# A change to a kernel

A Trainium2 kernel in Tile. Each change is traced through the code before it is run; then its result is given, and at the end why.

## The inputs

The reference program's inputs, by name, type and shape:

~~~text
x: float32 [3125, 256]
src: int32 [103125]
dst: int32 [103125]
edge_attr_16: float32 [103125, 16]
edge_attr_4: float32 [103125, 4]
L0_gnn_Wp: float32 [256, 256]
L0_gnn_a_src: float32 [1, 8, 32]
L0_gnn_a_trg: float32 [1, 8, 32]
L0_gnn_Wskip: float32 [256, 256]
L0_gnn_bias: float32 [256]
L0_mix_Wqkv: float32 [256, 768]
L0_mix_Wproj: float32 [256, 256]
L0_mix_bproj: float32 [256]
L0_mix_ln_g: float32 [256]
L0_mix_ln_b: float32 [256]
L0_mix_Wg1: float32 [256, 64]
L0_mix_bg1: float32 [64]
L0_mix_Wg2: float32 [64, 256]
L0_mix_bg2: float32 [256]
L0_ffn_gamma: float32 [256]
L0_ffn_beta: float32 [256]
L0_ffn_Wr: float32 [256, 8]
L0_ffn_br: float32 [8]
L0_ffn_W1: float32 [8, 256, 512]
L0_ffn_b1: float32 [8, 512]
L0_ffn_W2: float32 [8, 512, 256]
L0_ffn_b2: float32 [8, 256]
L1_gnn_W1: float32 [4, 64, 256]
L1_gnn_a1: float32 [4, 128]
L1_gnn_W2: float32 [256, 256]
L1_gnn_a2: float32 [512]
L1_mix_Wq: float32 [256, 256]
L1_mix_Wk: float32 [256, 256]
L1_mix_Wv: float32 [256, 256]
L1_mix_Wm: float32 [256, 256]
L1_mix_W1: float32 [512, 512]
L1_mix_W2: float32 [512, 256]
L1_mix_g1: float32 [256]
L1_mix_b1: float32 [256]
L1_mix_g2: float32 [256]
L1_mix_b2: float32 [256]
L1_ffn_sW1: float32 [256, 256]
L1_ffn_sb1: float32 [256]
L1_ffn_sW2: float32 [256, 128]
L1_ffn_sb2: float32 [128]
L1_ffn_sW3: float32 [128, 256]
L1_ffn_sb3: float32 [256]
L1_ffn_eW1: float32 [4, 256, 128]
L1_ffn_eb1: float32 [4, 128]
L1_ffn_eW2: float32 [4, 128, 64]
L1_ffn_eb2: float32 [4, 64]
L1_ffn_eW3: float32 [4, 64, 256]
L1_ffn_eb3: float32 [4, 256]
L1_ffn_gW: float32 [256, 4]
L1_ffn_gb: float32 [4]
L2_gnn_W: float32 [256, 256]
L2_gnn_att_src: float32 [4, 64]
L2_gnn_att_dst: float32 [4, 64]
L2_gnn_bias: float32 [256]
L2_gnn_gamma: float32 [256]
L2_gnn_beta: float32 [256]
L2_mix_Wq: float32 [256, 256]
L2_mix_Wkv: float32 [512, 256]
L2_mix_Wproj: float32 [256, 256]
L2_mix_bproj: float32 [256]
L2_ffn_Wr: float32 [256, 8]
L2_ffn_br: float32 [8]
L2_ffn_W1: float32 [8, 256, 256]
L2_ffn_b1: float32 [8, 256]
L2_ffn_g1: float32 [8, 256]
L2_ffn_be1: float32 [8, 256]
L2_ffn_m1: float32 [8, 256]
L2_ffn_v1: float32 [8, 256]
L2_ffn_W2: float32 [8, 256, 256]
L2_ffn_b2: float32 [8, 256]
L2_ffn_g2: float32 [8, 256]
L2_ffn_be2: float32 [8, 256]
L2_ffn_m2: float32 [8, 256]
L2_ffn_v2: float32 [8, 256]
L2_ffn_Wo: float32 [8, 256, 256]
L2_ffn_bo: float32 [8, 256]
L3_gnn_W_n: float32 [256, 256]
L3_gnn_attn_l: float32 [8, 32, 4]
L3_gnn_attn_r: float32 [8, 32, 4]
L3_gnn_attn_m: float32 [8, 16, 4]
L3_mix_kln_weight: float32 [8, 1, 32]
L3_mix_kln_bias: float32 [8, 1, 32]
L3_mix_vln_weight: float32 [8, 1, 32]
L3_mix_vln_bias: float32 [8, 1, 32]
L3_ffn_W1: float32 [256, 1024]
L3_ffn_b1: float32 [1024]
L3_ffn_Wg: float32 [1024, 8]
L3_ffn_bg: float32 [8]
L3_ffn_Wd: float32 [8, 1024, 256]
L3_ffn_bd: float32 [8, 256]
~~~

## The kernel

This version passes the check below. Parts that the changes do not touch are left out, as marked.

~~~python
from contextlib import ExitStack
from itertools import chain
import numpy as np
import concourse.bacc as bacc
import concourse.bass as bass
import concourse.tile as tile
from concourse import mybir
from concourse.bass_utils import run_bass_kernel_spmd
F32 = mybir.dt.float32
BF16 = mybir.dt.bfloat16
I32 = mybir.dt.int32
I16 = mybir.dt.int16
U8 = mybir.dt.uint8
AF = mybir.ActivationFunctionType
OP = mybir.AluOpType
AX = mybir.AxisListType
PSUM = bass.MemoryType.PSUM
DRAM = bass.MemoryType.DRAM
P = 128
N = 3125
TP = 125
NT = N // TP
C = 256
KC = C // P
# ... lines 25 to 32 left out
NS = -(-N // P)
# ... lines 34 to 50 left out
GROUPS = [(0, 4), (4, 4), (8, 4), (12, 4), (16, 3), (19, 3), (22, 3)]
def dview(ap, offset, dims):
    return bass.AP(tensor=ap.tensor, offset=ap.offset + offset, ap=[list(d) for d in dims])
class Net:
# ... lines 55 to 59 left out
        self.dram = ctx.enter_context(tc.tile_pool(name="dram", bufs=1, space=DRAM))
        self.norms = ctx.enter_context(tc.tile_pool(name="norms", bufs=7))
# ... lines 62 to 64 left out
        self.ident = c.tile([P, P], F32, name="ident")
        nc.vector.tensor_scalar(self.ident, d, 0.0, None, op0=OP.is_equal)
# ... lines 67 to 76 left out
        self.eps5 = c.tile([P, 1], F32, name="eps5")
# ... lines 78 to 195 left out
        self.has = c.tile([TP, NT], F32, name="has")
# ... lines 197 to 253 left out
    def transposed(self, psum, out, src, scale=None, shift=None, groups=GROUPS):
        nc = self.nc
        for i, (t0, nt) in enumerate(groups):
            for k in range(KC):
                p = psum.tile([P, 4, TP], F32, name="p_tr")
                for t in range(nt):
                    nc.tensor.transpose(p[:, t, :], src[:, t0 + t, k * P:(k + 1) * P], self.ident[:TP, :TP])
                o = out[:, k, t0 * TP:(t0 + nt) * TP]
                q = p[:, :nt, :].rearrange("p t n -> p (t n)")
                if scale is not None:
                    nc.vector.tensor_scalar(o, q, scale[:, k:k + 1], shift[:, k:k + 1], op0=OP.mult, op1=OP.add)
                elif (i + k) % 2:
                    nc.vector.tensor_copy(o, q)
                else:
                    nc.scalar.activation(o, q, AF.Copy)
    def weight(self, pool, name, rows=C):
# ... lines 270 to 275 left out
    def gnn_loads(self, pool, name, EC, wt=None):
        nc = self.nc
        w = pool.tile([P, KC, C + 2 * EC], F32, name="gw_" + name)
        nc.sync.dma_start(w[:, :, :C], self.ins[name + "_w"].rearrange("(k p) f -> p k f", p=P))
        wt = pool.tile([P, KC, C], F32, name="gwt_" + name) if wt is None else wt
        nc.scalar.dma_start(wt, self.ins[name + "_wt"].rearrange("(k p) f -> p k f", p=P))
        a = pool.tile([P, KC, 2 * EC], F32, name="ga_" + name)
        nc.sync.dma_start(a, self.ins[name + "_a"].rearrange("(k p) f -> p k f", p=P))
        return w, wt, a
    def gnn_products(self, loaded, psum, EC, tag):
        nc = self.nc
        w, wt, a = loaded
        for m in range(KC):
            p = psum.tile([P, 512], F32, name=tag)[:, :2 * EC]
            for k in range(KC):
                nc.tensor.matmul(p, wt[:, k, m * P:(m + 1) * P], a[:, k, :], start=(k == 0), stop=(k == KC - 1))
            nc.vector.tensor_copy(w[:, m, C:], p)
        return w
# ... lines 294 to 326 left out
        with tc.tile_pool(name="zero", bufs=1) as c:
# ... lines 328 to 336 left out
    def gnn_edges(self, name, H, EC, slope, masked=False):
# ... lines 338 to 436 left out
    def gnn_gather(self, att, sums, carry, H, eps=None, loop_slope=None):
# ... lines 438 to 520 left out
    def vec(self, pool, name, rows=C):
# ... lines 522 to 539 left out
    def experts(self, pool, name, E, rows, queues=None):
# ... lines 541 to 549 left out
    def moments(self, src, group):
        nc = self.nc
        t0, nt = group
        mv = self.norms.tile([TP, 4, 2], F32, name="mv")
        for t in range(nt):
            st = self.norms.tile([TP, nc.vector.BN_STATS_DIM], F32, name="bn_st")
            nc.vector.bn_stats(st, src[:, t0 + t, :])
            nc.vector.bn_aggr(mv[:, t, :], st)
        return mv
    def normed(self, out, src, group, mv):
        nc = self.nc
        t0, nt = group
        rstd = self.norms.tile([TP, 4], F32, name="rstd")
# ... lines 563 to 570 left out
        t0, nt = group
        mv = w.tile([TP, 4, 2], F32, name="mv")
# ... lines 573 to 576 left out
        rstd = w.tile([TP, 4], F32, name="rstd")
# ... lines 578 to 584 left out
        _, n, E = v.shape
# ... lines 586 to 590 left out
        one = pool.tile([TP, n, E], F32, name="one_" + tag)
# ... lines 592 to 599 left out
        _, n, E = v.shape
# ... lines 601 to 607 left out
        w1 = pool.tile([TP, n], F32, name="w1")
        nc.vector.tensor_scalar(w1, w2, 1.0, None, op0=OP.add)
# ... lines 610 to 619 left out
        _, n, E = v.shape
# ... lines 621 to 628 left out
        _, n, E = p.shape
# ... lines 630 to 646 left out
        _, n, E = wf.shape
# ... lines 648 to 655 left out
    def mm(self, p, pairs):
        for i, (a, b) in enumerate(pairs):
            self.nc.tensor.matmul(p, a, b, start=(i == 0), stop=(i == len(pairs) - 1))
# ... lines 659 to 680 left out
            gate = c.tile([P, KC, N], F32, name="gate")
# ... lines 682 to 698 left out
            inv = c.tile([P, KC], F32, name="inv")
# ... lines 700 to 751 left out
        bias = c.tile([P, C], F32, name="bias_row")
# ... lines 753 to 757 left out
        wskip, bias = weights
        for t in range(t0, t0 + nt):
            p = ps.tile([P, 4, P], F32, name="p_o").rearrange("p a b -> p (a b)")[:TP, :C]
# ... lines 761 to 768 left out
        w1 = self.experts(c, "L0_ffn_W1", E, C)
# ... lines 770 to 804 left out
    def keys_values(self, c, w, x, xn, xT, wkv, work, add=lambda i: None):
        nc, tc = self.nc, self.tc
        kv = c.tile([P, KC, P + 4], F32, name="kv")
        with tc.tile_pool(name="la1", bufs=1, space=PSUM) as ps1, tc.tile_pool(name="la4", bufs=3, space=PSUM) as ps, \
                tc.tile_pool(name="lat", bufs=2, space=PSUM) as pst:
# ... lines 810 to 842 left out
        qs = []
# ... lines 844 to 851 left out
        rows = w.tile([TP, 4, C], F32, name="msg_row", bufs=1)
# ... lines 853 to 872 left out
        wkv = c.tile([P, KC, 2 * C], F32, name="wkv")
# ... lines 874 to 876 left out
    def mix1(self, x, xn, xT, work=iter(()), results=None, wkv=None):
# ... lines 878 to 928 left out
            def ask(i):
                asked[i] = self.queries(w, ps, xT, wq, *GROUPS[i])
# ... lines 931 to 975 left out
    def elu(self, w, att, t0=0, nt=NT):
# ... lines 977 to 980 left out
    def elu_parts(self, w, att):
        nc = self.nc
        es = {}
        def scaled(t, p, inv):
# ... lines 985 to 994 left out
        def finish(t):
            nc.vector.scalar_tensor_tensor(att[:, t, :], es.pop(t), 1.0, att[:, t, :], op0=OP.min, op1=OP.add)
        return scaled, finish
    def elu_turned(self, minus, xT, att, t0, nt, ps):
        nc = self.nc
        half = nt // 2
        for a, na in ((t0, half), (t0 + half, nt - half)):
            for k in range(KC):
                p = ps.tile([P, 512], F32, name="p_o")
                for t in range(na):
                    nc.tensor.transpose(p[:, t * TP:(t + 1) * TP], att[:, a + t, k * P:(k + 1) * P], self.ident[:TP, :TP])
                nc.scalar.activation(xT[:, k, a * TP:(a + na) * TP], p[:, :na * TP], AF.Identity, bias=minus, scale=1.0)
                yield
    def ffn1_weights(self, c):
        nc = self.nc
        E = 4
        s1, s2, s3 = (self.weight(c, f"L1_ffn_sW{i}", rows=r) for i, r in ((1, 256), (2, 256), (3, 128)))
        sb1, sb2 = self.vec(c, "L1_ffn_sb1"), self.vec(c, "L1_ffn_sb2", rows=P)
        e1 = self.experts(c, "L1_ffn_eW1", E, C)
        e2 = self.experts(c, "L1_ffn_eW2", E, P)
        eb1 = self.vecs(c, "L1_ffn_eb1", E, P)
        e3 = c.tile([P, E // 2, C], F32, name="e3")
        nc.scalar.dma_start(e3, self.ins["L1_ffn_eW3"].rearrange("(j i) p f -> (i p) j f", i=2))
        eb2 = c.tile([P, E // 2], F32, name="eb2")
        with nc.allow_non_contiguous_dma("256 words"):
            nc.scalar.dma_start(eb2, dview(self.ins["L1_ffn_eb2"], 0, [[1, P], [P, E // 2]]))
        b3 = c.tile([E + 1, C], F32, name="b3")
        nc.sync.dma_start(b3[:E], self.ins["L1_ffn_eb3"])
        nc.sync.dma_start(b3[E:], dview(self.ins["L1_ffn_sb3"], 0, [[0, 1], [1, C]]))
        own = c.tile([E + 1, E // 2, 2, 64], F32, name="own")
        nc.gpsimd.iota(own, pattern=[[2, E // 2], [1, 2], [0, 64]], base=0, channel_multiplier=-1, allow_small_or_imprecise_dtypes=True)
        nc.vector.tensor_scalar(own, own, 0.0, None, op0=OP.is_equal)
# ... lines 1027 to 1033 stand in the diff
            c = s.enter_context(tc.tile_pool(name="f1", bufs=1))
            w = s.enter_context(tc.tile_pool(name="f1w", bufs=2))
            wr = s.enter_context(tc.tile_pool(name="f1r", bufs=3))
            ps = s.enter_context(tc.tile_pool(name="f1p", bufs=2, space=PSUM))
            s1, s2, s3, sb1, sb2, e1, e2, e3, eb1, eb2, b3, own, gw, gb = weights
            wfs, h1s, h2s, turns, hs, pairs = ({} for _ in range(6))
            def span(i):
# ... lines 1041 to 1047 stand in the diff
                wfs[i] = wr.tile([TP, nt, E + 1], F32, name="wf_1")
                nc.vector.memset(wfs[i][:, :, E:], 1.0)
                nc.vector.tensor_copy(wfs[i][:, :, :E], wf)
            def turn(i):
                n, _ = span(i)
                p = ps.tile([P, 512], F32, name="p_tr")[:E + 1]
                for t in range(GROUPS[i][1]):
                    nc.tensor.transpose(p[:, t * TP:(t + 1) * TP], wfs[i][:, t, :], self.ident[:TP, :TP])
                turns[i] = wr.tile([E + 1, 512], F32, name="wf_t")
                nc.scalar.activation(turns[i][:, :n], p[:, :n], AF.Copy)
            def shared1(i):
                n, cs = span(i)
                h1s[i] = w.tile([P, KC, 512], F32, name="h1")
                for m in range(KC):
                    p = ps.tile([P, 512], F32, name="p_tr")
                    self.mm(p[:, :n], [(s1[:, k, m * P:(m + 1) * P], xT[:, k, cs]) for k in range(KC)])
                    nc.scalar.activation(h1s[i][:, m, :n], p[:, :n], AF.Relu, bias=sb1[:, m:m + 1], scale=1.0)
            def shared2(i):
                n, _ = span(i)
                h1 = h1s.pop(i)
# ... lines 1068 to 1070 left out
                nc.scalar.activation(h2s[i][:, :n], p[:, :n], AF.Relu, bias=sb2[:, 0:1], scale=1.0)
            def first(i, j):
                n, cs = span(i)
                for e in (2 * j, 2 * j + 1):
                    p = ps.tile([P, 512], F32, name="p_tr")
                    self.mm(p[:, :n], [(e1[:, e, k, :], xT[:, k, cs]) for k in range(KC)])
                    hs[i, e] = w.tile([P, 512], F32, name="h1e")
                    nc.scalar.activation(hs[i, e][:, :n], p[:, :n], AF.Relu, bias=eb1[:, e, :], scale=1.0)
            def second(i, j):
                n, _ = span(i)
# ... lines 1081 to 1083 left out
                for u in range(2):
                    nc.tensor.matmul(p[64 * u:64 * u + 64, :n], e2[:, 2 * j + u, 0, :], hs.pop((i, 2 * j + u))[:, :n], start=True, stop=True)
                pair = pairs[i, j] = w.tile([P, 512], F32, name=f"pair{j}")
                nc.scalar.activation(pair[:, :n], p[:, :n], AF.Relu, bias=eb2[:, j:j + 1], scale=1.0)
                nc.vector.tensor_mul(pair[:, :n], pair[:, :n], g[:, :n])
            def third(i, a, b):
                t0, nt = GROUPS[i]
                for t in range(a, min(b, nt)):
                    ts = slice(t * TP, (t + 1) * TP)
                    q = ps.tile([TP, C], F32, name="p_y")
# ... lines 1094 to 1100 stand in the diff
            with tc.manual_schedule(engines={mybir.EngineType.PE}):
                columns(0)
                gate(0)
                for i in range(len(GROUPS) + 1):
# ... lines 1105 to 1109 left out
    def gnn2_out(self, x, xn, att, weights, t0=0, nt=NT):
        nc = self.nc
        for b in range(t0, t0 + nt, 2):
            n = min(2, t0 + nt - b)
            bias, gamma, beta = (r[:, None, :].to_broadcast([TP, n, C]) for r in weights)
# ... lines 1115 to 1118 left out
            mv = self.moments(a, (0, n))
            yield
            self.normed(a, a, (0, n), mv)
# ... lines 1122 to 1136 left out
    def gnn2_blocks(self, x, xn, att, weights, t0, nt):
        nc = self.nc
        for b in range(t0, t0 + nt, 3 if nt == 6 else 4):
# ... lines 1140 to 1145 left out
            mv = self.moments(a, (0, n))
            yield
            rstd = self.norms.tile([TP, 4], F32, name="rstd")
# ... lines 1149 to 1159 left out
    def mix2(self, x, xn, xT, work=iter(()), last=None):
        nc, tc = self.nc, self.tc
        with ExitStack() as s:
            c = s.enter_context(tc.tile_pool(name="m2", bufs=1))
            w = s.enter_context(tc.tile_pool(name="m2w", bufs=2))
            wq, wkv, wproj = (self.weight(c, "L2_mix_" + n) for n in ("Wq", "Wkv", "Wproj"))
# ... lines 1166 to 1199 left out
        nc.scalar.activation(var, var, AF.Sqrt, bias=eps, scale=1.0)
# ... lines 1201 to 1214 left out
        w1, w2, wo = ws
# ... lines 1216 to 1220 left out
        t0, nt = GROUPS[0]
        self.layernorm(xn, x, GROUPS[0])
        for k in range(KC):
            p = ps.tile([P, 4, TP], F32, name="p_o")
# ... lines 1225 to 1227 left out
    def ffn2(self, x, xn, xT, weights, tail=None, between=None):
        nc, tc = self.nc, self.tc
        E = 8
        with ExitStack() as s:
            w = s.enter_context(tc.tile_pool(name="f2w", bufs=2, reuse_waits="tile"))
            ws = s.enter_context(tc.tile_pool(name="f2r", bufs=3, reuse_waits="tile"))
# ... lines 1234 to 1251 left out
            def first(i, e):
                t0, nt = GROUPS[i]
                mid[i, e] = layer(i, e, 0, [xT[:, k, t0 * TP:(t0 + nt) * TP] for k in range(KC)])
# ... lines 1255 to 1315 left out
        H, D = 8, 32
# ... lines 1317 to 1320 left out
        whole = p_kv.rearrange("p m f -> p (m f)")
        nc.tensor.matmul(whole, zero[:, :P], zero, start=True, stop=False)
        for t0, nt in GROUPS:
# ... lines 1324 to 1369 left out
        for t0 in range(0, NT, 2):
# ... lines 1371 to 1383 left out
        w1 = self.weight(c, "L3_ffn_W1")
# ... lines 1385 to 1422 left out
        with self.tc.tile_pool(name="xt_p", bufs=4, space=PSUM) as ps:
            self.transposed(ps, xT, xn)
    def attend(self, name, xT, H, EC, slope, masked=False):
        self.gnn_nodes(name, xT, H, EC)
        return self.gnn_edges(name, H, EC, slope, masked)
class Dense(Net):
# ... lines 1429 to 1538 left out
    def begin(self, pool, x, xn, xT):
        nc, tc = self.nc, self.tc
        self.ctx_d = self.dram.tile([P, KC * (P + 1)], F32, name="ctx_d")
        with ExitStack() as s:
            c = s.enter_context(tc.tile_pool(name="c0", bufs=1))
            w = s.enter_context(tc.tile_pool(name="c0w", bufs=2))
            pst = s.enter_context(tc.tile_pool(name="c0t", bufs=2, space=PSUM))
# ... lines 1546 to 1567 left out
        wkv = c.tile([P, KC, 2 * C], F32, name=name)
# ... lines 1569 to 1589 left out
        with self.tc.tile_pool(name="foldp", bufs=1, space=PSUM) as ps1:
# ... lines 1591 to 1602 left out
        inv = c.tile([P, KC], F32, name="inv")
# ... lines 1604 to 1618 left out
    def columns(self, t):
        return max(0, t * TP * 33 // P - MARGIN), min(NE, -(-(t + 1) * TP * 33 // P) + MARGIN)
    def counts(self, pieces, later):
# ... lines 1622 to 1624 left out
        B = 10
        with ExitStack() as s:
# ... lines 1627 to 1629 left out
            wf = s.enter_context(tc.tile_pool(name="cntf", bufs=1))
# ... lines 1631 to 1731 left out
                gate = w.tile([P, KC, 512], F32, name="gate")
# ... lines 1733 to 1749 left out
    def nodes(self, c, name, H):
        HW = C + H
        return (c.tile([P, NS, HW + 31], F32, name="zs"), c.tile([P, NS, H], F32, name="bar"),
                self.dram.tile([H, N], F32, name="q_" + name))
    def logs(self, c, name, H):
        return c.tile([P, 2, NS, H], F32, name="log_s"), self.dram.tile([H, N], F32, name="log_" + name)
    def node_pieces(self, nodes, name, xT, H, slope, w, ps, logs=None, bias=None, gw=None):
        nc = self.nc
        zs, bar, q_d = nodes
        D = C // H
        HW = H * (D + 1)
        if gw is None:
            gw = self.gnn_weight(w, ps, name, H, "p_a")
# ... lines 1763 to 1768 left out
        for t0, nt in GROUPS:
# ... lines 1770 to 1776 left out
                e = w.tile([P, KC, 512], F32, name="gate")[:H, 0, :nt * TP]
# ... lines 1778 to 1780 left out
            while at < NS and min((at + 1) * P, N) <= (t0 + nt) * TP:
# ... lines 1782 to 1784 left out
                self.mm(p[:n], [(xT[:, k, t * P:t * P + n], gw[:, k, :C + H]) for k in range(KC)])
                zh = zs[:n, t, :HW].rearrange("p (h d) -> p h d", h=H)
                ph = p[:n, :C].rearrange("p (h d) -> p h d", h=H)
                if bias is None:
                    nc.scalar.activation(zh[:, :, :D], ph, AF.Copy)
# ... lines 1790 to 1792 left out
                yield t0 + nt + (4 if at < NS and min((at + 1) * P, N) > (t0 + nt) * TP else 0)
        nc.scalar.activation(bar, es, AF.Exp, scale=slope - 1.0)
        if logs:
            nc.gpsimd.tensor_copy(logs[0][:, 0], es)
            nc.gpsimd.tensor_scalar(logs[0][:, 1], es, slope - 1.0, None, op0=OP.mult)
        nc.scalar.activation(es, es, AF.Exp)
        nc.vector.tensor_scalar(es, es, 2.0 ** -30, None, op0=OP.mult)
        yield
        for h in range(H):
            zh = zs[:, :, h * (D + 1):(h + 1) * (D + 1)]
            nc.vector.tensor_mul(zh[:, :, :D], zh[:, :, :D], es[:, :, h:h + 1].to_broadcast([P, NS, D]))
# ... lines 1804 to 1815 stand in the diff
            work = self.node_pieces(nodes, name, xT, H, slope, w, ps, bias=bias, gw=gw)
            mix(work)
            for _ in work:
                pass
        return nodes
    def weigh(self, w, q, bar, a, n, K, width=875):
        pt = w.tile([P, width], F32, name="pt")
        self.nc.vector.scalar_tensor_tensor(pt[:K, :n], q, bar, a[:K, :n], op0=OP.max, op1=OP.mult)
        return pt
    def count_tile(self, w, t, d0, n, loops, width=875):
        nc = self.nc
        K = min(P, N - t * P)
        a = w.tile([P, width], U8, name="a")
        nc.sync.dma_start(a[:K, :n], self.count_d[t, :K, d0:d0 + n])
        if loops:
            lo, hi = max(t * P, d0), min(t * P + K, d0 + n)
            if lo < hi:
                nc.vector.tensor_add(a[:K, lo - d0:hi - d0], a[:K, lo - d0:hi - d0], self.ident[:K, lo - t * P:hi - t * P])
        return a, K
    def dense_pairs(self, att, nodes, then):
        nc, tc = self.nc, self.tc
        H, D = 8, 32
        W = D + 1
        zs, bar, q_d, log_s, log_d = nodes
        ENGINES = {mybir.EngineType.PE, mybir.EngineType.DVE, mybir.EngineType.Activation, mybir.EngineType.Pool, mybir.EngineType.SP}
        with ExitStack() as s:
            def room(name, bufs, **kw):
                return s.enter_context(tc.tile_pool(name=name, bufs=bufs, reuse_waits="tile", **kw))
            wq, wa, wp, wo, we = room("daq", 2), room("daa", 5), room("dap", 5), room("dao", 2), room("dae", 2)
            in_loop = s.enter_context(ExitStack())
            ps_q, ps_n, ps_f, ps_t = (in_loop.enter_context(tc.tile_pool(name=n, bufs=bufs, space=PSUM, reuse_waits="tile"))
                                      for n, bufs in (("dapq", 1), ("dapn", 2), ("dapf", 3), ("dapt", 1)))
            turns, ends = [], []
            M = 4
# ... lines 1850 to 1858 left out
            def turned(o, k, wait, write):
                for _ in range(wait):
                    yield
                p = ps_t.tile([P, 4, P], F32, name="p_o")[:TP]
# ... lines 1863 to 1866 left out
                inv = wo.tile([TP, 4, 2], F32, name="inv")[:, :k]
# ... lines 1868 to 1877 left out
            def near_rows(u):
                c, h = near[u]
                qs[u] = wq.tile([P, nq], F32, name="q_head")
# ... lines 1881 to 1888 left out
                pt = pts[n] = wp.tile([P, 2, M * TP], F32, name="pt")
# ... lines 1890 to 1933 left out
            def far_sums(m):
                u, t = divmod(m, NS)
                K = min(P, N - t * P)
# ... lines 1937 to 1952 left out
            qs, counts, pts, here, accs, logs, fars, far_pts, far_accs = ({} for _ in range(9))
            with tc.manual_schedule(engines=ENGINES):
# ... lines 1955 to 1963 left out
                for n in range(NN + 1):
# ... lines 1965 to 1971 left out
                    if m <= NF and n >= 4 * m:
                        if m < NF:
# ... lines 1974 to 1976 left out
                            v, k = divmod(m, NS)
                            if k == NS - 1 and v + 1 < H // 2:
# ... lines 1979 to 1986 left out
                while turns or ends:
                    piece()
                in_loop.close()
                last = s.enter_context(tc.tile_pool(name="dapl", bufs=8, space=PSUM, reuse_waits="tile"))
# ... lines 1991 to 2006 stand in the diff
                for t in range(nt + bool(finish)):
                    if t < nt:
                        b, at = divmod(t, half)
                        p = ps.tile([P, 512], F32, name="p_o")[:TP, :3 * P].rearrange("p (i f) -> p i f", i=3)
                        for i, o in enumerate(os):
                            nc.tensor.transpose(p[:, i, :], o[:, b, at * TP:(at + 1) * TP], self.ident)
                    if t and finish:
                        finish(t0 + t - 1)
                    yield
                    if t < nt:
                        inv = wo.tile([TP, 4], F32, name="inv", bufs=2)
                        nc.vector.tensor_scalar(inv, p[:, 2, :].rearrange("p (i j) -> p i j", j=32)[:, :, 0], 1e-30, None, op0=OP.max)
                        nc.vector.reciprocal(inv, inv)
                        scaled(t0 + t, p, inv)
# ... lines 2021 to 2023 left out
            def ask(c, i0):
                t0, nt = chunks[c]
                d0, n = t0 * TP, nt * TP
                for i in range(i0, i0 + 2):
# ... lines 2028 to 2034 stand in the diff
                for c, (t0, nt) in enumerate(chunks):
                    d0, n = t0 * TP, nt * TP
                    half = (nt + 1) // 2
                    banks = [(0, half * TP), (half * TP, n)]
                    qs = queries.pop(t0)
                    acc = [ps1.tile([P, 2, 512], F32, name=f"acc{i}") for i in range(3)]
                    for t in range(NS):
                        a, K = self.count_tile(wa, t, d0, n, loops)
                        pts = [self.weigh(wp, qs[i][:K, :n], bar[:K, t, i:i + 1], a, n, K) for i in range(4)]
                        st = dict(start=(t == 0), stop=(t == NS - 1))
                        for i0 in (0, 2):
                            for b, (b0, b1) in enumerate(banks):
                                for i in range(i0, i0 + 2):
                                    for f in (0, 32):
                                        r = 64 * (i % 2) + f
                                        nc.tensor.matmul(acc[i // 2][r:r + 32, b, :b1 - b0], zs[:K, t, i * W + f:i * W + f + 32],
                                                         pts[i][:K, b0:b1], **st)
                        for b, (b0, b1) in enumerate(banks):
                            for i in range(4):
                                z = i * W + D
                                nc.tensor.matmul(acc[2][32 * i:32 * i + 32, b, :b1 - b0],
# ... lines 2056 to 2061 stand in the diff
                    if t0 + nt < NT:
                        ask(c + 1, 2)
                    os = []
                    for i, p in enumerate(acc):
                        o = wo.tile([P, 2, 512], F32, name=f"o{i}")
                        for b, (b0, b1) in enumerate(banks):
                            nc.scalar.activation(o[:, b, :b1 - b0], p[:, b, :b1 - b0], AF.Copy)
                        os.append(o)
# ... lines 2070 to 2075 stand in the diff
                    pass
                work = then(t0, nt, ps)
                if early:
# ... lines 2079 to 2110 stand in the diff
        src = c.tile([P, NE], I32, name="src_i")
        nc.sync.dma_start(src, ins["src_t"])
        dst = c.tile([P, NE], F32, name="dst_f")
        attn_m = c.tile([P, EC], F32, name="attn_m")
        for q in range(4):
            nc.sync.dma_start(attn_m[32 * q:32 * q + 16, :], ins["L3_gnn_attn_m"])
        gw = c.tile([P, KC, C + 2 * EC], F32, name="gw3")
        with ExitStack() as s:
# ... lines 2119 to 2123 left out
            nc.gpsimd.tensor_copy(gw, self.gnn_weight(w, ps, "g3", EC))
            dst_d = self.dram.tile([1, NE2 * P], I16, name="dst_row16")
# ... lines 2126 to 2130 left out
        return src, dst, attn_m, gw, c.tile([TP, NT, EC], F32, name="er"), dst_d
    def edge_attention(self, x, xT, weights, pieces, then):
        nc, tc, ins = self.nc, self.tc, self.ins
        H, D, EC = 8, 32, 32
        HW = H * (D + 1)
        W = HW + EC
        src, dst, attn_m, gw, er, dst_d = weights
        table = self.dram.tile([N, W], F32, name="tab3")
        with ExitStack() as s:
            with ExitStack() as s2:
                wz = s2.enter_context(tc.tile_pool(name="eaz", bufs=1))
# ... lines 2142 to 2152 left out
            wz = s.enter_context(tc.tile_pool(name="eg", bufs=3))
            w = s.enter_context(tc.tile_pool(name="ew", bufs=2))
            wt = s.enter_context(tc.tile_pool(name="et", bufs=1))
            ps = s.enter_context(tc.tile_pool(name="ep", bufs=1, space=PSUM))
            pst = s.enter_context(tc.tile_pool(name="ept", bufs=2, space=PSUM))
            ps3 = s.enter_context(tc.tile_pool(name="ep3", bufs=2, space=PSUM))
            near = ps.tile([P, 256], F32, name="near")
            iota, node = near[:, :TP], near[:TP, 128:128 + NT]
            near_e = ps.tile([P, 4, SC, H], F32, name="near_e")
            nc.vector.tensor_copy(iota, self.iota[:, :TP])
            node_sb = w.tile([TP, NT], F32, name="node")
            nc.gpsimd.iota(node_sb, pattern=[[TP, NT]], base=0, channel_multiplier=1, allow_small_or_imprecise_dtypes=True)
            nc.vector.tensor_copy(node, node_sb)
            work = [pieces(wt, pst)]
# ... lines 2167 to 2175 left out
            rows, efs, masks, zs, hots, ohs, terms, acc, done = ({} for _ in range(9))
            def load(i):
                c0, n = steps[i]
                rows[i] = w.tile([TP, SC * P], I16, name="row", bufs=4)
                self.part_dma(nc.sync, rows[i], dview(dst_d, c0 * P, [[0, TP], [1, SC * P]]))
                efs[i] = w.tile([P, 2 * P], F32, name="ef", bufs=4)
                nc.sync.dma_start(efs[i], ins["edge16_s"][i])
                masks[i] = w.tile([P, SC, 4], F32, name="mask", bufs=5)
                nc.sync.dma_start(masks[i][:, :n, :], ins["edge4_t"][:, c0:c0 + n, :])
# ... lines 2185 to 2253 left out
                        inv = w.tile([TP, H], F32, name="inv")
# ... lines 2255 to 2289 left out
    def route(self, c, one, nj):
        nc, tc = self.nc, self.tc
        _, T, E = one.shape
        node = c.tile([P, nj], I32, name="node_of")
# ... lines 2294 to 2387 left out
        w1 = self.weight(c, "L3_ffn_W1")
# ... lines 2389 to 2395 left out
        turned = b[:, 2 * Q + 3 * C:2 * Q + 3 * C + KC * 3 * TP].rearrange("p (k n) -> p k n", k=KC)
# ... lines 2397 to 2408 left out
        w1, b1, wg, bg = weights
        n = nt * TP
        _, xn, xT = room
        mv = w.tile([TP, nt, 2], F32, name="mv")
# ... lines 2413 to 2416 left out
        rstd = w.tile([TP, nt], F32, name="rstd")
# ... lines 2418 to 2447 left out
        _, one = self.first_max(w, prob, "1")
# ... lines 2449 to 2465 left out
    def routed3(self, ones, hid_d, parts, out):
        nc, tc = self.nc, self.tc
        E, F = 8, 8
        NJ = (N + E * (P - 1)) // P
        y_d = self.dram.tile([N + NJ * P, C], F32, name="y_d")
# ... lines 2471 to 2482 left out
            def rows(j):
                hr = hrs[j] = w.tile([P, HID + 1 + C], F32, name="hid_tile", bufs=4)
                nc.gpsimd.indirect_dma_start(out=hr, out_offset=None, in_=hid_d,
                                             in_offset=bass.IndirectOffsetOnAxis(ap=node[:, j:j + 1], axis=0))
                hts[j] = w.tile([P, F, P], F32, name="hid_t", bufs=2)
                for i in range(2):
                    p = ps.tile([P, 4, P], F32, name="p_t")
                    for f in range(4):
                        nc.tensor.transpose(p[:, f, :], hr[:, (4 * i + f) * P:(4 * i + f + 1) * P], self.ident)
                    if i:
                        nc.vector.tensor_copy(hts[j][:, 4:, :], p)
                    else:
                        nc.scalar.activation(hts[j][:, :4, :], p, AF.Copy)
# ... lines 2496 to 2525 left out
        wskip, bias = skip
        wr, br, g, b, ones, share = gate
        ts = slice(t0, t0 + nt)
        mv = w.tile([TP, 9, 2], F32, name="mv")
# ... lines 2530 to 2533 left out
                ys[k] = ps.tile([P, 512], F32, name="p_o")[:TP, :C]
# ... lines 2535 to 2552 left out
        rstd = w.tile([TP, 9], F32, name="rstd")
# ... lines 2554 to 2559 left out
        side = w.tile([P, 512], F32, name="side", bufs=2)
# ... lines 2561 to 2569 left out
                p = ps.tile([P, 512], F32, name="p_o")
# ... lines 2571 to 2575 left out
            p = ps.tile([P, 512], F32, name="p_o")[:E, :na * TP]
# ... lines 2577 to 2582 left out
        p = ps.tile([P, 4, P], F32, name="p_o")[:TP]
# ... lines 2584 to 2610 left out
        w1 = c.tile([P, KC, 2, E, C], F32, name="w1_0")
# ... lines 2612 to 2621 left out
    def routed0(self, x, xn, xT, xn_d, gate, weights, next_weights):
        nc, tc = self.nc, self.tc
        E = 8
        NJ = (2 * N + E * (P - 1)) // P
        y_d = self.dram.tile([2 * N + NJ * P, C], F32, name="y0_d")
        _, _, g, b, ones, share = gate
        w1, w2, b1, b2 = weights
        with ExitStack() as s:
# ... lines 2630 to 2640 left out
            def rows(j, k):
                if not k:
                    pxs[j] = ps.tile([P, KC, P], F32, name="p_x")
                    xts[j] = w.tile([P, KC, P], F32, name="x_t")
                nc.tensor.transpose(pxs[j][:, k, :], xrs[j][:, k * P:(k + 1) * P], self.ident)
                nc.vector.tensor_scalar(xts[j][:, k, :], pxs[j][:, k, :], g[:, k:k + 1], b[:, k:k + 1], op0=OP.mult, op1=OP.add)
            def first(j):
                mat[j] = nc.values_load(mats[0:1, j:j + 1], engines=(mybir.EngineType.PE, mybir.EngineType.DVE), min_val=0, max_val=(E - 1) * C)
                p = ps.tile([P, 2, C], F32, name="p_h")
                for i in range(2):
                    self.mm(p[:, i, :], [(xts[j][:, k, :], w1v[:, k, i, bass.ds(mat[j], C)]) for k in range(KC)])
                hs[j] = w.tile([P, 2, C], F32, name="h")
                for i in range(2):
                    nc.vector.tensor_add(hs[j][:, i, :], p[:, i, :], b1v[:, i, bass.ds(mat[j], C)])
                nc.scalar.activation(hs[j], hs[j], AF.Gelu)
# ... lines 2656 to 2677 left out
    def results0(self, pool, y_d, share, x, xn):
        nc = self.nc
        landed = {}
        def load(i):
            t0, nt = GROUPS[i]
            landed[i] = xn[:, t0:t0 + nt, :], pool.tile([TP, 4, C], F32, name="y_in")[:, :nt, :]
            for r, y in enumerate(landed[i]):
                own = y_d[r * N:(r + 1) * N, :].rearrange("(p t) f -> p t f", p=TP)
                self.part_dma(nc.gpsimd if r else nc.sync, y, own[:, t0:t0 + nt, :])
        def add(i):
            t0, nt = GROUPS[i]
            for r, y in enumerate(landed[i]):
# ... lines 2690 to 2692 left out
        return load, add
    def scatter(self, y_d, to, j, y, group):
        st = self.nc.gpsimd.indirect_dma_start(out=y_d, out_offset=bass.IndirectOffsetOnAxis(ap=to[:, j:j + 1], axis=0),
                                               in_=y, in_offset=None)
        self.tc.declare_no_dep(st.ins, group=group, reason="each place has a row of its own")
        self.tc.add_to_no_dep_group(group, st.ins)
    def run(self, x_in, out):
        nc, tc = self.nc, self.tc
# ... lines 2701 to 2707 stand in the diff
        for i, (t0, nt) in enumerate(((0, 4), (4, 4), (8, 8), (16, 9))):
            self.part_dma(nc.scalar if i % 2 else nc.sync, x[:, t0:t0 + nt, :], x_v[:, t0:t0 + nt, :])
        out_v = out.rearrange("(t p) c -> p t c", p=TP)
        self.begin(pool, x, xn, xT)
        ok = nc.values_load(self.ok[0:1, 0:1], min_val=0, max_val=1)
        with tc.If(ok > 0) as either:
            with ExitStack() as late:
# ... lines 2715 to 2717 left out
    def layers(self, x, xn, xT, out, late):
        nc, tc = self.nc, self.tc
        xn_d = self.dram.tile([N, C], F32, name="xn_d")
        with tc.tile_pool(name="hold", bufs=1) as hold:
            with tc.tile_pool(name="skip", bufs=1) as sp:
                held = []
                s = ExitStack()
                da = s.enter_context(tc.tile_pool(name="da", bufs=1))
                nodes = self.nodes(da, "g0", 8) + self.logs(da, "g0", 8)
                self.counts(lambda c, w: self.mix0_pieces(x, xn, xT, nodes, c, w),
                            lambda: held.extend((self.gnn0_weights(sp), self.gate0_weights(sp, hold))))
                skip, gate = held
                self.dense_pairs(xn, nodes, lambda w, ps, t0, nt: self.outputs0(w, ps, x, xn, xT, xn_d, skip, gate, t0, nt))
                s.close()
                pre = ExitStack()
                with tc.tile_pool(name="ffn0", bufs=1, reuse_waits="tile") as wp:
                    weights = self.routed0_weights(wp)
                    ready = []
                    def following(ps):
                        if ready:
                            return self.gnn_products(ready[0], ps, 4, "p_q"), ready[1]
# ... lines 2739 to 2755 stand in the diff
        att = rp.tile([TP, NT, C], F32, name="att")
        gw = [self.row(rp, "L2_gnn_" + n) for n in ("gamma", "beta")]
        with tc.tile_pool(name="node2", bufs=1) as ap:
            nodes = self.beside(ap, "g2", xT, 4, 0.2, lambda work: self.mix2(x, xn, xT, work, gw[-1]), self.row(ap, "L2_gnn_bias", P))
            tail = self.dense(nodes, lambda t, p, inv: self.gnn2_scaled(att, t, p, inv),
                              lambda t0, nt, ps: self.gnn2_blocks(x, xn, att, gw, t0, nt), loops=True,
                              early=lambda ps: self.ffn2_first(x, xn, xT, ps))
        with tc.tile_pool(name="layer3", bufs=1) as lp:
            ones = lp.tile([TP, NT, 8], BF16, name="one_e")
            hid_d = self.dram.tile([N, HID + 1 + C], F32, name="hid_d")
            room = self.room3(xT)
            with tc.tile_pool(name="edges", bufs=1, reuse_waits="tile") as ep:
                rest = []
                def between():
                    right.close()
                    rest.extend((self.edge_weights(ep), self.mix3_weights(ep), self.route3_weights(ep)))
                with tc.tile_pool(name="ffn2", bufs=1, reuse_waits="tile") as wp:
                    self.ffn2(x, xn, xT, self.ffn2_weights(wp, norms), tail, between)
# ... lines 2774 to 2779 left out
    def general(self, x, xn, xT, out):
# ... lines 2781 to 2786 left out
        with tc.tile_pool(name="ffn0", bufs=1) as wp:
            weights = self.ffn0_weights(wp)
# ... lines 2789 to 2796 left out
        with tc.tile_pool(name="elu", bufs=2) as w:
            for _ in self.elu(w, xn):
                pass
        with tc.tile_pool(name="at_p", bufs=2, space=PSUM) as ps:
            self.transposed(ps, xT, xn)
        sums, carry = self.attend("g1b", xT, 1, 1, 0.01)
        with tc.tile_pool(name="ffn1", bufs=1) as wp:
            weights = self.ffn1_weights(wp)
# ... lines 2805 to 2810 left out
        with tc.tile_pool(name="ffn2", bufs=1, reuse_waits="tile") as wp:
            weights = self.ffn2_weights(wp, self.ffn2_norms(wp))
# ... lines 2813 to 2820 left out
        with tc.tile_pool(name="m3", bufs=2) as w, tc.tile_pool(name="m3p", bufs=3, space=PSUM) as ps:
            for _ in self.mix3(w, ps, x, xn, xT, self.mix3_weights(w)):
                pass
        with tc.tile_pool(name="ffn3", bufs=1) as wp:
# ... lines 2825 to 2828 left out
def head_blocks(a):
    H, D, T = a.shape
# ... lines 2831 to 2887 left out
~~~

## The check

Each version is built for the chip and then run in the instruction-level simulator with its race detector on. The run must end, and the outputs must be finite and agree with the reference within bounds. A version can fail by a data race, a semaphore race, a deadlock, NaN or inf, wrong values, a read of memory that it has not written, or a refusal by the build. The simulator fills memory that was never written with NaN and refuses most reads of bytes that still belong to an earlier tile. Tile gives a tile its slot at its first write; tiles of one tag take their slots in the order in which the code first writes them, while other ready work may be reordered; a deadlock over slots is found when the kernel is built.

## Change 1, to the kernel above

~~~diff
--- before.py
+++ after.py
@@ -1027,7 +1027,7 @@
         own = own.rearrange("e j i p -> e j (i p)")
         gw, gb = self.weight(c, "L1_ffn_gW"), self.row(c, "L1_ffn_gb")
         return s1, s2, s3, sb1, sb2, e1, e2, e3, eb1, eb2, b3, own, gw, gb
-    def ffn1(self, x, xn, xT, weights):
+    def ffn1(self, x, xn, xT, weights, turned=0):
         nc, tc = self.nc, self.tc
         E = 4
         with ExitStack() as s:
@@ -1041,7 +1041,8 @@
                 t0, nt = GROUPS[i]
                 return nt * TP, slice(t0 * TP, (t0 + nt) * TP)
             def columns(i):
-                self.transposed(ps, xT, xn, groups=[GROUPS[i]])
+                if i >= turned:
+                    self.transposed(ps, xT, xn, groups=[GROUPS[i]])
             def gate(i):
                 nt = GROUPS[i][1]
                 wf = self.top2(wr, self.softmax(wr, self.scores(wr, ps, xT[:, :, span(i)[1]], nt, gw, gb)))
@@ -1094,7 +1095,7 @@
                     self.mm(q, [(h2s[i][:, ts], s3[:, 0, :])] + [(pairs[i, j][:, ts], e3[:, j, :]) for j in range(E // 2)]
                             + [(turns[i][:, ts], b3)])
                     nc.vector.tensor_add(x[:, t0 + t, :], x[:, t0 + t, :], q)
-            for g in GROUPS:
+            for g in GROUPS[turned:]:
                 self.layernorm(xn, x, g)
             steps = ((0, shared1), (1, lambda i: third(i, 0, 2)), (0, lambda i: first(i, 0)), (1, lambda i: third(i, 2, 4)), (0, turn),
                      (0, shared2), (0, lambda i: second(i, 0)), (0, lambda i: first(i, 1)), (-1, columns), (0, lambda i: second(i, 1)), (-1, gate))
@@ -1804,12 +1805,6 @@
             nc.vector.tensor_copy(zh[:, :, D], es[:, :, h])
             if h % 2:
                 yield
-    def dense_nodes(self, c, name, xT, H, slope):
-        nodes = self.nodes(c, name, H)
-        with self.tc.tile_pool(name="dn", bufs=1) as w, self.tc.tile_pool(name="dnp", bufs=4, space=PSUM) as ps:
-            for _ in self.node_pieces(nodes, name, xT, H, slope, w, ps):
-                pass
-        return nodes
     def beside(self, c, name, xT, H, slope, mix, bias=None, gw=None):
         nodes = self.nodes(c, name, H)
         with self.tc.tile_pool(name="dn", bufs=1) as w, self.tc.tile_pool(name="dnp", bufs=1, space=PSUM) as ps:
@@ -1991,16 +1986,16 @@
                 ends = [then(we, last, n0 + nn, nn), then(we, last, *FAR0)]
                 while ends:
                     ends = [e for e in ends if next(e, self) is not self]
-    def dense(self, nodes, scaled, then, finish=None, loops=False, early=None):
+    def dense(self, nodes, scaled, then, finish=None, loops=False, early=None, first=None, onward=None, **side):
         nc, tc = self.nc, self.tc
         H, D = 4, 64
         W = D + 1
         zs, bar, q_d = nodes
         with ExitStack() as s:
-            wq = s.enter_context(tc.tile_pool(name="daq", bufs=6))
-            wa = s.enter_context(tc.tile_pool(name="daa", bufs=4))
-            wp = s.enter_context(tc.tile_pool(name="dap", bufs=7))
-            wo = s.enter_context(tc.tile_pool(name="dao", bufs=1))
+            wq = s.enter_context(tc.tile_pool(name="daq", **side, bufs=6))
+            wa = s.enter_context(tc.tile_pool(name="daa", **side, bufs=4))
+            wp = s.enter_context(tc.tile_pool(name="dap", **side, bufs=7))
+            wo = s.enter_context(tc.tile_pool(name="dao", **side, bufs=1))
             ps1 = s.enter_context(tc.tile_pool(name="dap1", bufs=1, space=PSUM))
             ps = s.enter_context(tc.tile_pool(name="dapp", bufs=2, space=PSUM))
             def turned(os, t0, nt, half):
@@ -2028,7 +2023,7 @@
                     q = wq.tile([P, 875], F32, name="q_head")
                     nc.scalar.dma_start(q[:, :n], dview(q_d, i * N + d0, [[0, P], [1, n]]))
                     queries.setdefault(t0, []).append(q)
-            work = iter(())
+            work = first(wo, ps) if first else iter(())
             with tc.manual_schedule(engines={mybir.EngineType.PE, mybir.EngineType.DVE, mybir.EngineType.Activation}):
                 for i in (0, 2):
                     ask(0, i)
@@ -2056,6 +2051,8 @@
                                                  zs[:K, t, z:z + 32], pts[i][:K, b0:b1], **st)
                         if t == 12 and t0 + nt < NT:
                             ask(c + 1, 0)
+                        elif t == 12 and onward:
+                            go = onward(wq, wa, wp, wo, ps1, ps)
                         next(work, None)
                     for _ in work:
                         pass
@@ -2070,6 +2067,8 @@
                     work = turned(os, t0, nt, half)
                     if t0 + nt < NT:
                         work = chain(work, then(t0, nt, ps))
+                if onward:
+                    return go(chain(work, then(t0, nt, ps)))
                 if early:
                     early(ps)
                 for _ in work:
@@ -2079,32 +2078,111 @@
                     return work
                 for _ in work:
                     pass
-    def dense_one(self, x, name, xT, slope):
-        nc, tc = self.nc, self.tc
-        with ExitStack() as s:
-            c = s.enter_context(tc.tile_pool(name="da", bufs=1))
-            zs, bar, q_d = self.dense_nodes(c, name, xT, 1, slope)
-            q = c.tile([P, N], F32, name="q_all")
-            nc.scalar.dma_start(q, dview(q_d, 0, [[0, P], [1, N]]))
-            wa = s.enter_context(tc.tile_pool(name="daa", bufs=4))
-            wp = s.enter_context(tc.tile_pool(name="dap", bufs=6))
-            wo = s.enter_context(tc.tile_pool(name="dao", bufs=4))
-            ps = s.enter_context(tc.tile_pool(name="dapp", bufs=2, space=PSUM))
-            for t0, nt in GROUPS:
-                d0, n = t0 * TP, nt * TP
-                acc = [ps.tile([TP, C + 1], F32, name=f"acc{i}") for i in range(nt)]
-                for t in range(NS):
-                    a, K = self.count_tile(wa, t, d0, n, False)
-                    pt = self.weigh(wp, q[:K, d0:d0 + n], bar[:K, t, :], a, n, K)
-                    for i in range(nt):
-                        nc.tensor.matmul(acc[i], pt[:K, i * TP:(i + 1) * TP], zs[:K, t, :C + 1],
-                                         start=(t == 0), stop=(t == NS - 1))
-                for i in range(nt):
-                    inv = wo.tile([TP, 1], F32, name="inv")
-                    nc.vector.tensor_scalar(inv, acc[i][:, C:], 1e-30, None, op0=OP.max)
-                    nc.vector.reciprocal(inv, inv)
-                    nc.vector.scalar_tensor_tensor(x[:, t0 + i, :], acc[i][:, :C], inv, x[:, t0 + i, :],
-                                                   op0=OP.mult, op1=OP.add)
+    def attention_one(self, x, xT, name, slope, w, load):
+        nc = self.nc
+        zs = self.xn_flat[:, :NS * (C + 1)].rearrange("p (t f) -> p t f", f=C + 1)
+        bar, eds = (w.tile([P, NS], F32, name=n) for n in ("bar_1", "ed_1"))
+        shift = w.tile([P, 1], F32, name="shift_1")
+        nc.gpsimd.memset(shift, -30.0 * float(np.log(2.0)))
+        nc.gpsimd.memset(eds, 0.0)
+        q_d = self.dram.tile([1, N], F32, name="q_" + name)
+        gws = []
+        def first(wo, ps):
+            wt = wo.tile([P, 2, 512], F32, name="o2")[:, 0, :].rearrange("p (k f) -> p k f", k=KC)
+            loaded = self.gnn_loads(w, name, 1, wt)
+            yield
+            gws.append(self.gnn_products(loaded, ps, 1, "p_o"))
+            yield
+        def node(t, ps):
+            n = min(P, N - t * P)
+            p = ps.tile([P, 512], F32, name="p_o")[:n, :C + 2]
+            self.mm(p, [(xT[:, k, t * P:t * P + n], gws[0][:, k, :]) for k in range(KC)])
+            e = zs[:n, t, C:]
+            nc.scalar.activation(e, p[:, C:C + 1], AF.Exp, bias=shift[:n], scale=1.0)
+            nc.scalar.activation(bar[:n, t:t + 1], p[:, C:C + 1], AF.Exp, scale=slope - 1.0)
+            nc.vector.tensor_copy(eds[:n, t:t + 1], p[:, C + 1:])
+            nc.scalar.activation(zs[:n, t, :C], p[:, :C], AF.Identity, scale=e)
+        def rows(a, b, ps):
+            p = ps.tile([P, 512], F32, name="p_o")[:b - a, :P]
+            nc.tensor.transpose(p, eds[:, a:b], self.ident)
+            q = w.tile([NS, P], F32, name="q_row")
+            nc.scalar.activation(q[:b - a], p, AF.Exp, scale=1.0 - slope)
+            whole = min(b, N // P)
+            nc.sync.dma_start(q_d[:, a * P:whole * P].rearrange("o (t p) -> (o t) p", p=P), q[:whole - a])
+            if b > whole:
+                nc.sync.dma_start(q_d[:, whole * P:], q[whole - a:b - a, :N - whole * P])
+        known = [0]
+        cuts = [0, 17, NS]
+        def nodes(t1, ps):
+            while known[0] < NS and min((known[0] + 1) * P, N) <= t1 * TP:
+                t = known[0]
+                known[0] += 1
+                node(t, ps)
+                yield
+                if t + 1 in cuts:
+                    rows(cuts[cuts.index(t + 1) - 1], t + 1, ps)
+                    yield
+        def onward(wq, wa, wp, wo, ps1, ps):
+            qs = {}
+            def ask(i):
+                t0, nt = GROUPS[i]
+                qs[i] = wq.tile([P, 875], F32, name="q_head")
+                nc.scalar.dma_start(qs[i][:, :nt * TP], dview(q_d, t0 * TP, [[0, P], [1, nt * TP]]))
+            def columns(i):
+                t0, nt = GROUPS[i]
+                mv = self.moments(x, GROUPS[i])
+                yield
+                rstd = self.norms.tile([TP, 4], F32, name="rstd")
+                nc.scalar.activation(rstd[:, :nt], mv[:, :nt, 1], AF.Sqrt, bias=self.eps5[:TP], scale=1.0)
+                yield
+                nc.vector.reciprocal(rstd[:, :nt], rstd[:, :nt])
+                out = wo.tile([P, 2, 512], F32, name=f"o{i % 2}").rearrange("p b n -> p (b n)")[:TP].rearrange("p (t c) -> p t c", c=C)
+                for t in range(nt):
+                    nc.vector.tensor_scalar(out[:, t, :], x[:, t0 + t, :], mv[:, t, 0:1], rstd[:, t:t + 1], op0=OP.subtract, op1=OP.mult)
+                    yield
+                for k in range(KC):
+                    p = ps.tile([P, 512], F32, name="p_o")
+                    for t in range(nt):
+                        nc.tensor.transpose(p[:, t * TP:(t + 1) * TP], out[:, t, k * P:(k + 1) * P], self.ident[:TP, :TP])
+                    nc.scalar.activation(xT[:, k, t0 * TP:(t0 + nt) * TP], p[:, :nt * TP], AF.Copy)
+                    yield
+            ask(0)
+            ask(1)
+            def go(work):
+                pairs = 0
+                for i, (t0, nt) in enumerate(GROUPS):
+                    d0, n = t0 * TP, nt * TP
+                    q = qs.pop(i)
+                    accs = []
+                    for j in range(0, nt, 2):
+                        accs.append(ps1.tile([P, 2, 512], F32, name=f"acc{pairs % 3}"))
+                        pairs += 1
+                    for t in range(NS):
+                        if t == cuts[1] and i == 0:
+                            for _ in work:
+                                pass
+                        a, K = self.count_tile(wa, t, d0, n, False)
+                        pt = self.weigh(wp, q[:K, :n], bar[:K, t:t + 1], a, n, K)
+                        for j in range(nt):
+                            nc.tensor.matmul(accs[j // 2][:TP, j % 2, :C + 1], pt[:K, j * TP:(j + 1) * TP], zs[:K, t, :],
+                                             start=(t == 0), stop=(t == NS - 1))
+                        for _ in range(1 if i else 2):
+                            next(work, None)
+                        if t == 8 and i == 0:
+                            load()
+                        if t == 20 and i + 2 < len(GROUPS):
+                            ask(i + 2)
+                    for _ in work:
+                        pass
+                    for j in range(nt):
+                        acc = accs[j // 2][:TP, j % 2, :]
+                        inv = wo.tile([TP, 1], F32, name="inv_1", bufs=4)
+                        nc.vector.tensor_scalar(inv, acc[:, C:C + 1], 1e-30, None, op0=OP.max)
+                        nc.vector.reciprocal(inv, inv)
+                        nc.vector.scalar_tensor_tensor(x[:, t0 + j, :], acc[:, :C], inv, x[:, t0 + j, :], op0=OP.mult, op1=OP.add)
+                    work = columns(i)
+            return go
+        return first, nodes, onward
     def edge_weights(self, c):
         nc, ins = self.nc, self.ins
         EC = 32
@@ -2701,7 +2779,8 @@
         self.setup_dense()
         pool = self.ctx.enter_context(tc.tile_pool(name="x", bufs=1))
         x = pool.tile([TP, NT, C], F32, name="x")
-        self.xn_all = pool.tile([P, NT, C], F32, name="xn")
+        self.xn_flat = pool.tile([P, NT * C + 32], F32, name="xn")
+        self.xn_all = self.xn_flat[:, :NT * C].rearrange("p (t c) -> p t c", c=C)
         xn = self.xn_all[:TP]
         xT = pool.tile([P, KC, N], F32, name="xT")
         x_v = x_in.rearrange("(t p) c -> p t c", p=TP)
@@ -2739,17 +2818,26 @@
                         pp = pre.enter_context(tc.tile_pool(name="pre1", bufs=1, side="right"))
                         ready.extend((self.gnn_loads(pp, "g1", 4, skip[0]), self.keys_values_weight1(pp)))
                     y_d, (gw1, wkv) = self.routed0(x, xn, xT, xn_d, gate, weights, following)
-            with tc.tile_pool(name="da", bufs=1) as c, tc.tile_pool(name="elu", bufs=2) as w:
-                nodes = self.beside(c, "g1", xT, 4, 0.01, lambda work: self.mix1(x, xn, xT, work, (y_d, gate[-1]), wkv), gw=gw1)
+            f1 = ExitStack()
+            with ExitStack() as one:
+                da = ExitStack()
+                nodes = self.beside(da.enter_context(tc.tile_pool(name="da", bufs=1)), "g1", xT, 4, 0.01,
+                                    lambda work: self.mix1(x, xn, xT, work, (y_d, gate[-1]), wkv), gw=gw1)
                 pre.close()
-                minus = w.tile([P, 1], F32, name="minus", bufs=1)
+                w = one.enter_context(tc.tile_pool(name="elu", bufs=2, side="right"))
+                w1 = one.enter_context(tc.tile_pool(name="one", bufs=1, side="right"))
+                minus = w1.tile([P, 1], F32, name="minus")
                 nc.gpsimd.memset(minus, -1.0)
                 scaled, finish = self.elu_parts(w, xn)
-                self.dense(nodes, scaled, lambda t0, nt, ps: self.elu_turned(minus, xT, xn, t0, nt, ps), finish)
-        with tc.tile_pool(name="ffn1", bufs=1) as wp:
-            weights = self.ffn1_weights(wp)
-            self.dense_one(x, "g1b", xT, 0.01)
-            self.ffn1(x, xn, xT, weights)
+                weights = []
+                def load():
+                    da.close()
+                    weights.extend(self.ffn1_weights(f1.enter_context(tc.tile_pool(name="ffn1", bufs=1))))
+                first, later, onward = self.attention_one(x, xT, "g1b", 0.01, w1, load)
+                self.dense(nodes, scaled, lambda t0, nt, ps: chain(self.elu_turned(minus, xT, xn, t0, nt, ps), later(t0 + nt, ps)),
+                           finish, first=first, onward=onward, side="right")
+            self.ffn1(x, xn, xT, weights, len(GROUPS) - 1)
+            f1.close()
         norms = self.ffn2_norms(late.enter_context(tc.tile_pool(name="bn2", bufs=1)))
         right = ExitStack()
         rp = right.enter_context(tc.tile_pool(name="att2", bufs=1, side="right"))
~~~

### Trace

1. The diff, in order.
   - `ffn1` gains `turned=0`. `columns` and the layernorm loop skip groups below it.
   - `dense_nodes` is removed.
   - `dense` gains `first`, `onward` and `**side`. Pools `daq`, `daa`, `dap` and `dao` may go to the right side.
   - `work = first(wo, ps)` replaces an empty iterator. `go = onward(...)` is called at `t == 12` of the last chunk, and `return go(chain(...))` ends `dense`.
   - `dense_one` is replaced by `attention_one`: `zs` in `xn_flat`, new `bar_1`, `ed_1`, `shift_1`, `q_row`, DRAM `q_d`, tags `q_head`, `pt`, `a`, `o0`..`o2`, `inv_1`, and PSUM `acc0`..`acc2`, `p_o`.
   - `run` makes `xn_flat` of `NT * C + 32` columns.
   - `layers` reorders the pools, and `load` closes `da` and opens `ffn1`. `ffn1` is called with `len(GROUPS) - 1` = 6.

2. Does `zs` fit in `xn_flat`? NS = ceil(3125/128) = 25, so 25 * 257 = 6425 columns, and the tile has 6400 + 32 = 6432. It fits.

3. Does `zs` overwrite `xn` tiles not yet turned? `nodes(t1)` admits node t only when min((t+1)*128, 3125) <= t1*125, and its columns end at (t+1)*257. At t1 = 18, 2250/128 gives 17 nodes ending at column 4369, while turned tiles reach 4608. At t1 = 25, everything has been turned. `elu_turned` comes before `later` in the chain, so the transposes precede the overwrite. Closed.

4. Is the weight buffer sound? `wt` is `o2[:, 0, :]`, 512 columns viewed as [P, 2, 256]. `gnn_loads` writes it at the first `next(work, None)`, and `gnn_products` reads it at the second. Chunk 0 allocates its own `o2` only after its 25 trips, so the one slot is free by then. The products fill columns 256 and 257 of `gw`, which `node` reads as `p[:, C:C+1]` and `p[:, C+1:]`.

5. Is the mathematics the same? `zs` holds z * exp(es) * 2^-30 through `shift`, `bar` holds exp((slope-1) es) and q holds exp((1-slope) ed). `weigh` takes max(q, bar) times the count, which with the exp(es) in `zs` is the leaky exponential with exp(slope * ed) divided out. The ratio is unchanged. `scale=e` is a [n, 1] SBUF operand written by the preceding ScalarE instruction; Tile supplies that wait.

6. PSUM: `dap1` takes three tiles of two banks and `dapp` takes two banks, eight in all. In `go`, group 0 uses acc0 and acc1, group 1 uses acc2 and acc0, and the VectorE reads of group 0's acc0 stand earlier. Each output row set `accs[j // 2][:TP, j % 2, :C + 1]` is 257 fp32 in one bank, with one accumulation group per bank. The Trainium skill (PSUM) clears `has_written` for the bank and written quadrants at a group's first matmul, so no other open group is disturbed.

7. `rows`: for (0, 17), `whole` = 17, so q_d columns 0..2175 are written from 17 rows. For (17, 25), `whole` = 24, so 7 rows go to 2176..3071, and `q[7:8, :53]` goes to 3072..3124. The shapes agree and `eds` was zeroed, so node 24's unwritten partitions transpose as zeros. Every byte of q_d is eventually written.

8. Are those q_d bytes written before `ask(0)` and `ask(1)` read them? `onward` has no yield in its own body, so calling it runs `ask(0)` and `ask(1)` at once. They issue `nc.scalar.dma_start(qs[i][:, :nt * TP], dview(q_d, t0 * TP, ...))` over columns 0..499 and 500..999. The call stands at `elif t == 12 and onward`, before that trip's `next(work, None)`. So 12 advances of `work` have been made in the last chunk, on t = 0..11.

9. What have 12 advances emitted? The chunk list is left out. The `q_head` and `pt` widths of 875 bound a chunk at 7 tiles, and `3 if nt == 6 else 4` together with the cut at 17 suits 6, 6, 6, 7. Under those, `work` in the last chunk belongs to the chunk ending at tile 18. `turned` yields twice for each of the 6 tiles and once more for `finish`, which is 13. `elu_turned` yields for two halves and two k, which is 4. That is 17 yields, and the twelfth advance emits no node.

10. Which node comes first? At t1 = 12, 1500/128 leaves 11 nodes known, so this is node 11. Nodes 12..16 take advances 19..23, and `rows(0, 17)` is emitted on the twenty-fourth, at trip t = 23. `ask(0)` at trip 12 therefore precedes the first `nc.sync.dma_start(q_d...)` in program order.

11. Could another split rescue this? With 7, 6, 6, 6, t1 = 19 allows 18 nodes after 12 known at t1 = 13; 13 + 4 advances are spent first, and the cut at 17 comes on the twenty-third. With 7, 7, 7, 4, 15 + 4 advances are spent before any node. `rows` could fall in an earlier chunk only if the third chunk from the end already finished at tile 18 or later, which four chunks of at most 7 cannot do: the last two would hold at most 7 tiles and the first two at least 18. The drain `for _ in work` comes after the trip loop, too late.

12. Could Tile reorder it? Dependencies follow the traced order. The read at trip 12 has no earlier writer of `q_d`, so no wait ties it to `rows`. The later write would instead wait on the read. q_d is a fresh DRAM tile of this attention, so its bytes were never written. Those `q_head` tiles feed `weigh` for groups 0 and 1.

13. Remaining places. `ask(i + 2)` at t = 20 follows the drain at `cuts[1]`, so all of q_d is written. `load()` at t = 8 closes `da` after the last read of the old `zs` and `bar`. `columns(0)` rewrites `xT` only in group 1, after node 24. `ffn1` layernorms and turns only group 6; `columns(0..5)` turned the rest in `go`. None of these fails. The space total cannot be formed from the printed pools.

14. Forecast: the fault met first is the q_d load issued at trip 12 of the last chunk, before the first row write at about trip 17. It is independent of scheduling, and depends only on the unseen chunk list, which the width of 875 bounds. The expected failure is a read of memory never written.

Verdict before the run: it reads memory that it has not written, or goes out of bounds (chance of passing: 12 in 100).

### Result

The version produced NaN or inf.

~~~text
NonfiniteError: q_g1b_13602 has 64000 nan elements, 100%
~~~

## Trying a fix

Steps 8 to 10 found this: q_g1b is the DRAM tile q_d, and 64000 is 128 partitions times 500 columns, one load by ask(0) or ask(1). Both loads must follow rows(0, 17), which is drained before go is entered.

~~~diff
--- before.py
+++ after.py
@@ -2147,7 +2147,7 @@
                     nc.scalar.activation(xT[:, k, t0 * TP:(t0 + nt) * TP], p[:, :nt * TP], AF.Copy)
                     yield
-            ask(0)
-            ask(1)
             def go(work):
+                ask(0)
+                ask(1)
                 pairs = 0
                 for i, (t0, nt) in enumerate(GROUPS):
~~~

At the entry of go the last chunk's work is drained, so columns 0 to 2175 are written and Tile ties both loads to those writes. The loads cover 0 to 999. The six q_head slots suffice, since the last chunk's weigh calls stand earlier. The risk is a second fault hidden so far, in the right-side pools, the space total or the aliasing of xn_flat; the printed lines show none. Chance of passing: 82 in 100.

The patched version passed the check.

The run confirms that both loads now follow writes covering their columns; it was not made on a chip. The patch cures the fault and gives up the early issue beside the last chunk's trips. An earlier first cut would be another place to mend. The forecast's "the last chunk's work is drained" is inexact: the previous chunk's work is drained there, while the last chunk's own enters `go` undrained.

## Why change 1 failed

The deciding rule is that Tile takes dependencies in traced order: a read traced before its writer gets no wait on it. Before the change, `dense_nodes` exhausted `node_pieces` before `dense_one` issued its load of `q_all`, so every write of that DRAM tile was traced first. A chip would be harmed too: the load would take whatever DRAM held. That was not run.

The trace in hindsight. The forecast was right, and steps 8 to 12 decided it. The verdict also allowed going out of bounds, which did not happen.

Step 14 says "The expected failure is a read of memory never written"; that is the cause, but the checker reported it as nonfinite data, since the unwritten DRAM held NaN. Steps 9 and 11 rested on the left-out chunk list; the result agrees with them but does not print the split. The recounts of 17 and 11 nodes and 4369 columns hold. Step 5 calls the writer of `e` the preceding ScalarE instruction; the activation that writes `bar` stands between them, which does not change the conclusion. The trace named no second fault, and the patched version showed none in the check.

To carry over. When a load is issued early inside another loop while its data is written by a generator advanced one step per trip, count the advances up to the load and check that the covering write has already been emitted.
